# A change to a kernel

A Trainium2 kernel in raw Bass. Each change is traced through the code before it is run; then its result is given, and at the end why.

## The inputs

From the reference program:

~~~python
kernel_name = 'mk_conv_seq_d1_conv_nchw256_r4_f70084'
_drawn_inputs = setup_inputs
def setup_inputs(seed: int=0):
    np.random.seed(seed)
    _w = jnp.asarray
    def _rec_inputs():
        import jax
        import jax.numpy as jnp
        _gk = jax.random.key(seed)
        x = -0.0002091 + 1 * jax.random.normal(jax.random.fold_in(_gk, 1), (32, 64, 56, 56), jnp.float32)
        return x
    x = _rec_inputs()
    def _L0_conv_setup():
        import jax, jax.numpy as jnp
        import numpy as np
        EPS = 1e-05
        def _conv3x3(x, w, stride=1):
            return jax.lax.conv_general_dilated(x, w, window_strides=(stride, stride), padding=((1, 1), (1, 1)), dimension_numbers=('NCHW', 'OIHW', 'NCHW'))
        def _bn(x, gamma, beta, mean, var):
            inv = gamma * jax.lax.rsqrt(var + EPS)
            return x * inv[None, :, None, None] + (beta - mean * inv)[None, :, None, None]
        key = jax.random.key(seed)
        ks = jax.random.split(key, 11)
        N, C, H, W = (32, 64, 56, 56)
        x = jax.random.normal(ks[0], (N, C, H, W), dtype=jnp.float32)
        fan = C * 9
        w1 = jax.random.normal(ks[1], (C, C, 3, 3), dtype=jnp.float32) / np.sqrt(fan)
        w2 = jax.random.normal(ks[2], (C, C, 3, 3), dtype=jnp.float32) / np.sqrt(fan)
        g1 = jax.random.uniform(ks[3], (C,), dtype=jnp.float32, minval=0.5, maxval=1.5)
        b1 = jax.random.normal(ks[4], (C,), dtype=jnp.float32) * 0.1
        m1 = jax.random.normal(ks[5], (C,), dtype=jnp.float32) * 0.1
        v1 = jax.random.uniform(ks[6], (C,), dtype=jnp.float32, minval=0.5, maxval=1.5)
        g2 = jax.random.uniform(ks[7], (C,), dtype=jnp.float32, minval=0.5, maxval=1.5)
        b2 = jax.random.normal(ks[8], (C,), dtype=jnp.float32) * 0.1
        m2 = jax.random.normal(ks[9], (C,), dtype=jnp.float32) * 0.1
        v2 = jax.random.uniform(ks[10], (C,), dtype=jnp.float32, minval=0.5, maxval=1.5)
        return {'x': x, 'w1': w1, 'g1': g1, 'b1': b1, 'm1': m1, 'v1': v1, 'w2': w2, 'g2': g2, 'b2': b2, 'm2': m2, 'v2': v2}
    _L0_conv_all = _L0_conv_setup()
    _L0_conv_in = {k: v for k, v in _L0_conv_all.items() if k in ('w1', 'g1', 'b1', 'm1', 'v1', 'w2', 'g2', 'b2', 'm2', 'v2')}
    del _L0_conv_all
    return {'x': x, 'L0_conv_w1': _L0_conv_in['w1'], 'L0_conv_g1': _L0_conv_in['g1'], 'L0_conv_b1': _L0_conv_in['b1'], 'L0_conv_m1': _L0_conv_in['m1'], 'L0_conv_v1': _L0_conv_in['v1'], 'L0_conv_w2': _L0_conv_in['w2'], 'L0_conv_g2': _L0_conv_in['g2'], 'L0_conv_b2': _L0_conv_in['b2'], 'L0_conv_m2': _L0_conv_in['m2'], 'L0_conv_v2': _L0_conv_in['v2']}
def setup_inputs(seed=0):
    import zlib
    import numpy as np
    out = dict(_drawn_inputs(seed))
    spreads = {}
    factors = {}
    for name, (base, spread) in spreads.items():
        noise = np.random.default_rng([zlib.crc32(name.encode()), seed]).standard_normal(out[name].shape)
        drawn = base * np.exp(spread * noise) if base else spread * noise
        out[name] = jnp.asarray(drawn.astype(out[name].dtype))
    for name, factor in factors.items():
        out[name] = (out[name] * factor).astype(out[name].dtype)
    return out
~~~

## The kernel

This version passes the check below. Lines that stand in the diff are not repeated here, as marked.

~~~python
from contextlib import ExitStack
import concourse.bass as bass
from concourse import mybir
F32 = mybir.dt.float32
F32R = mybir.dt.float32r
ALU = mybir.AluOpType
ACT = mybir.ActivationFunctionType
EPS = 1e-5
XBUFS = 2
ROWS, COLUMNS = 56, 56
TBUFS = 4
OUTER = {1: {3: 0, 0: 1}, 2: {3: 0, 0: 1}}
WARM_UP = 5
EVEN, ODD, SUM_T1, SUM_T2 = range(4)
def residual_block(nc, x, w1, w2, params, out):
    N, _, C, _ = x.shape
    H, W = ROWS, COLUMNS
    P = 2 * C
# ... lines 19 to 57 stand in the diff
        psum = ctx.enter_context(nc.psum_tensor("psum", [P, 2, 4, 512], F32))
        x_in = [sem(f"x_in{i}") for i in range(XBUFS)]
        w_in = {1: sem("w1_in"), 2: sem("w2_in")}
        bn_in = sem("bn_in")
        mat_zeroed = sem("mat_zeroed")
        zeroed = sem("zeroed")
        bits_set = sem("bits_set")
        var_ready = sem("var_ready")
        std_ready = sem("std_ready")
        inv_ready = sem("inv_ready")
        bn_step = {1: sem("bn_step1"), 2: sem("bn_step2")}
        scale_ready = {1: sem("scale1_ready"), 2: sem("scale2_ready")}
        bias_ready = sem("bias_ready")
        prep = {1: sem("prep1"), 2: sem("prep2")}
        outer_taps = {1: sem("outer_taps1"), 2: sem("outer_taps2")}
# ... lines 73 to 84 stand in the diff
        joined = {1: sem("joined1"), 2: sem("joined2")}
        outer = {1: sem("outer1"), 2: sem("outer2")}
        hidden_ready = sem("hidden_ready")
        out_ready = sem("out_ready")
        stored = [sem("stored_a"), sem("stored_b")]
        x_rows = x.rearrange("n p c r -> n (p c) r")
        out_rows = out.rearrange("n p c s (h r) -> n (p c) h s r", h=2)
        hid_data = hidden[:, 0:2 * (HPLANE + 1)].rearrange("p (s r) -> p s r", s=2)[:, :, 0:NP * (WQ + 1)] \
            .rearrange("p s (r c) -> p s r c", c=WQ + 1)
        hid_cols = hidden[:, 0:2 * HPLANE].rearrange("p (s r) -> p s r", s=2)[:, :, 0:NP * (WQ + 1)] \
            .rearrange("p s (r c) -> p s r c", c=WQ + 1)
        def wait(eng, semaphore, value):
            if isinstance(value, int) and value <= 0:
                return
            eng.wait_ge(semaphore, value)
# ... lines 100 to 109 stand in the diff
        def there_is(s, image):
            return not isinstance(s, int) or 0 <= image < N
        X_BLOCKS = ((0, 0, 1, 0), (0, 1, 0, 0), (0, 1, 1, 1), (1, 0, 0, 1), (1, 0, 1, 2), (1, 1, 0, 2))
        HID_BLOCKS = ((0, 0, 0, 1), (0, 0, 1, 0), (0, 1, 0, 0), (1, 0, 1, 2), (1, 1, 0, 2), (1, 1, 1, 1))
        FILTERS = {"inner1": (1, slice(1, 3)), "outer1": (1, slice(0, 4, 3)), "all2": (2, slice(0, 4))}
        def chain(eng, semaphore):
            done = [0]
            def after(ins):
                done[0] += 1
                ins.then_inc(semaphore, 1)
                eng.wait_ge(semaphore, done[0])
            return after
        def double_inner_filters(eng, conv, after):
            w, g, total = w_raw[conv], g_t[conv], g_sum[conv]
            after(eng.tensor_tensor(total[:], w[:, :, 0, :], w[:, :, 2, :], ALU.add))
            eng.tensor_tensor(g[:, 1], total[:], w[:, :, 1, :], ALU.add)
            after(eng.tensor_tensor(g[:, 2], total[:], w[:, :, 1, :], ALU.subtract))
        def double_outer_filters(conv):
            nc.scalar.wait_ge(w_in[conv], 16)
            nc.scalar.activation(g_t[conv][:, 0], w_raw[conv][:, :, 0, :], ACT.Copy, scale=2.0)
            nc.scalar.activation(g_t[conv][:, 3], w_raw[conv][:, :, 2, :], ACT.Copy,
                                 scale=-2.0).then_inc(outer_taps[conv], 1)
        def fill_matrix(copy, which, blocks):
            conv, filters = FILTERS[which]
            for far, ki, mo, kh in blocks:
                half = slice(ki * C, ki * C + C)
                ins = copy(wmat[conv][half, filters, far, mo * C:mo * C + C], g_t[conv][half, filters, kh, :])
            ins.then_inc(mat_filled[which], 1)
        def scale_matrix(eng, which):
            conv, filters = FILTERS[which]
            eng.wait_ge(mat_filled[which], 1)
            eng.wait_ge(scale_ready[conv], 1)
            part = wmat[conv][:, filters].rearrange("p i f (s c) -> p i (f s) c", c=C)
            row = inv[:, 2 + (conv - 1) * C:2 + conv * C]
            scale = row.unsqueeze(1).unsqueeze(1).broadcast_to((P, part.shape[1], 4, C))
            eng.tensor_tensor(part, part, scale, ALU.mult).then_inc(mat_ready[which], 1)
        def high_weights(which):
            conv, part = FILTERS[which]
            nc.scalar.wait_ge(mat_ready[which], 1)
            nc.scalar.activation(w_hi[conv][:, part], wmat[conv][:, part], ACT.Copy).then_inc(whi_ready[which], 1)
        def low_weights(eng, which):
            conv, part = FILTERS[which]
            eng.wait_ge(whi_ready[which], 1)
            eng.tensor_tensor(w_lo[conv][:, part], wmat[conv][:, part], w_hi[conv][:, part].bitcast(F32),
                              ALU.subtract).then_inc(wlo_ready[which], 1)
        def newton_step(eng, after, part):
            after(eng.tensor_tensor(tmp[:, part], inv[:, part], inv[:, part], ALU.mult))
# ... lines 157 to 178 stand in the diff
        def load(eng, n, k):
            eng.dma_start(x_sb[:, k % XBUFS, :], x_rows[n]).then_inc(x_in[k % XBUFS], 16)
        block = ctx.enter_context(nc.Block())
        @block.sync
        def _(sp):
# ... lines 184 to 211 stand in the diff
            after(pool.tensor_tensor(inv[:, row], inv[:, row], bn[:, 8 + C:8 + 2 * C], ALU.mult))
            pool.tensor_scalar(inv[:, row], inv[:, row], 0.5, None, ALU.mult).then_inc(scale_ready[2], 1)
            scale_matrix(pool, "inner1")
            scale_matrix(pool, "outer1")
            after = chain(pool, prep[2])
# ... lines 217 to 229 stand in the diff
            nc.vector.reciprocal(inv[:, 2 + C:], inv[:, 2 + C:]).then_inc(inv_ready, 1)
            dve.wait_ge(inv_ready, 1)
            newton_step(dve, after, part)
            nc.vector.tensor_tensor(inv[:, 0:2], inv[:, 0:2], bn[:, 0:2], ALU.mult)
            after(nc.vector.tensor_tensor(inv[:, row], inv[:, row], bn[:, 8:8 + C], ALU.mult))
# ... lines 235 to 252 stand in the diff
                nc.vector.tensor_tensor(x_part(x_lo, k, places), full,
                                        x_part(x_hi, k, places).bitcast(F32),
                                        ALU.subtract).then_inc(xlo_ready[which], 1)
            def join(conv, n, half, before):
                r0, r1 = (HALF1, HALF2)[conv - 1][half]
                width = (r1 - r0) * WQ
                dve.wait_ge(z_ready[conv], 2 * n + half + 1)
                dve.wait_ge(inner[conv], 2 * (2 * n + half) + 2)
                wait(dve, *((hidden_ready if before[0] == 1 else out_ready), 2 * before[1] + half + 1))
                t1 = psum[:, half, SUM_T1, 0:width].unsqueeze(1).broadcast_to((P, 2, width))
                nc.vector.tensor_tensor(psum[:, half, EVEN:ODD + 1, 0:width], t1, z[:, half, :, 0:width],
                                        ALU.add).then_inc(joined[conv], 1)
# ... lines 265 to 277 stand in the diff
                nc.vector.tensor_tensor(t_outer[:, :, rows], hid_cols[:, :, rows, 0:WQ],
                                        hid_cols[:, :, rows, 1:WQ + 1], ALU.subtract).then_inc(th_ready["outer"], 1)
            def split_hidden(which, n, b, half=None):
                full, hi, lo = hidden_parts(which, b, half)
                dve.wait_ge(hhi_ready[which], n + 1 + (half or 0))
                nc.vector.tensor_tensor(lo, full, hi.bitcast(F32), ALU.subtract).then_inc(hlo_ready[which], 1)
            def step(s, k):
                ahead, now, last = there_is(s, s + 1), there_is(s, s), there_is(s, s - 1)
                ka, kl = (k + 1) % 4, (k + 3) % 4
                if is_step(s, N):
# ... lines 288 to 300 stand in the diff
                if there_is(s, s - 2):
                    join(2, s - 2, 1, before_conv2(s - 2))
                if last:
                    sum_hidden(s - 1)
                    difference_hidden(s - 1)
# ... lines 306 to 321 stand in the diff
                    low_weights(dve, "inner1")
                if ahead:
                    split_x("inner", s + 1, ka)
                if last:
                    join(2, s - 1, 0, before_conv2(s - 1))
                if is_step(s, -1):
                    low_weights(dve, "outer1")
                if ahead:
                    split_x("outer", s + 1, ka)
# ... lines 331 to 337 stand in the diff
            act.wait_ge(var_ready, 1)
            nc.scalar.activation(inv[:], var[:], ACT.Sqrt).then_inc(std_ready, 1)
            def copy(to, taps):
                return nc.scalar.activation(to, taps, ACT.Copy)
            double_outer_filters(1)
            act.wait_ge(outer_taps[1], 1)
            act.wait_ge(mat_zeroed, 1)
            fill_matrix(copy, "outer1", X_BLOCKS)
            double_outer_filters(2)
# ... lines 347 to 353 stand in the diff
                j0, j1 = HALF2[half]
                width = (j1 - j0) * WQ
# ... lines 356 to 369 stand in the diff
                width = (r1 - r0) * WQ
                act.wait_ge(inner[conv], 2 * (2 * n + half) + 1)
                t2 = psum[:, half, SUM_T2, 0:width]
                nc.scalar.activation(z[:, half, 0, 0:width], t2, ACT.Identity, bias=bias[:, conv - 1:conv])
                nc.scalar.activation(z[:, half, 1, 0:width], t2, ACT.Identity, bias=bias[:, conv - 1:conv],
                                     scale=-1.0).then_inc(z_ready[conv], 1)
            def relu(rows, pairs, sums):
                return nc.scalar.activation(hid_data[rows, :, pairs, 0:WQ], sums[rows], ACT.Relu)
            def relu_hidden(n, half):
                k0, k1 = HALF1[half]
                act.wait_ge(outer[1], 2 * n + half + 1)
                wait(act, th_ready["outer"], n)
                src = psum[:, half, EVEN:ODD + 1, 0:(k1 - k0) * WQ].rearrange("p s (r q) -> p s r q", q=WQ)
                if half == 0:
                    relu(slice(0, C), 0, src[:, :, 0, :])
                    relu(slice(0, P), slice(1, k1), src[:, :, 1:, :]).then_inc(hidden_ready, 1)
                else:
                    end = k1 - k0 - 1
                    relu(slice(C, P), NP - 1, src[:, :, end, :])
                    relu(slice(0, P), slice(k0, NP - 1), src[:, :, 0:end, :]).then_inc(hidden_ready, 1)
            def relu_out(n, half):
                j0, j1 = HALF2[half]
                act.wait_ge(outer[2], 2 * n + half + 1)
                wait(act, stored[half], 16 * n)
                nc.scalar.activation(out_sb[:, half], psum[:, half, EVEN:ODD + 1, 0:(j1 - j0) * WQ],
                                     ACT.Relu).then_inc(out_ready, 1)
            def step(s, k):
                ahead, now, last = there_is(s, s + 1), there_is(s, s), there_is(s, s - 1)
# ... lines 398 to 409 stand in the diff
                    copy_sum(2, N - 1, 1)
                    return
                if is_step(s, 0):
                    act.wait_ge(prep[2], 2)
                    act.wait_ge(outer_taps[2], 1)
# ... lines 415 to 427 stand in the diff
                    copy_sum(1, s, 1)
                if last:
                    residual(s - 1, kl, 0)
                if there_is(s, s - 2):
                    relu_out(s - 2, 1)
                if last:
                    high_hidden("outer", s - 1, kl % 2)
                    copy_sum(2, s - 1, 0)
                    residual(s - 1, kl, 1)
                if is_step(s, 0):
                    high_weights("all2")
                if ahead:
                    high_x("inner", s + 1, ka)
                if is_step(s, -1):
                    high_weights("outer1")
                if now:
                    relu_hidden(s, 0)
                if ahead:
                    high_x("outer", s + 1, ka)
                if last:
                    copy_sum(2, s - 1, 1)
            run(act, step)
        @block.tensor
        def _(pe):
            def sum_products(conv, half, i, bank, passes, onto):
                r0, r1 = (HALF1, HALF2)[conv - 1][half]
                width = (r1 - r0) * WQ
                whole = 1 - half if conv == 1 else 0
# ... lines 456 to 493 stand in the diff
                                     start=True, stop=True).then_inc(bits_set, 1)
            for _ in range(WARM_UP):
                nc.tensor.matmul(psum[:, 1, ODD, 0:MAXN], hidden[:, 0:P], hidden[:, 0:MAXN],
                                 start=True, stop=True).then_inc(bits_set, 1)
            pe.wait_ge(wlo_ready["inner1"], 1)
            def step(s, k):
                now, last, store = there_is(s, s), there_is(s, s - 1), there_is(s, s - 2)
                if is_step(s, N):
                    for half in range(2):
                        outer_products(2, N - 2, k % 2, half)
                        inner_products_2(N - 1, half, half)
                    return
                for half in range(2):
                    if now:
                        pe.wait_ge(xlo_ready["inner"], s + 1)
                        wait(pe, joined[2], 2 * (s - 2) + half + 1)
                        for i, bank in ((2, SUM_T2), (1, SUM_T1)):
                            sum_products(1, half, i, bank, passes_of(1, i, k % 2), False).then_inc(inner[1], 1)
                    if store:
                        pe.wait_ge(hlo_ready["outer"], s if is_step(s, N + 1) else s - 1)
                        outer_products(2, s - 2, k % 2, half)
                if is_step(s, 1):
                    pe.wait_ge(wlo_ready["all2"], 1)
                for half in range(2):
                    if last:
                        inner_products_2(s - 1, half)
                    if is_step(s, 0):
                        pe.wait_ge(wlo_ready["outer1"], 1)
                    if now:
                        pe.wait_ge(xlo_ready["outer"], s + 1)
                        outer_products(1, s, k % 2, half)
            run(pe, step)
def kernel(**inputs):
    import numpy as np
    import concourse.bacc as bacc
    from concourse.bass_utils import run_bass_kernel_spmd
    given = {name: np.asarray(a) for name, a in inputs.items()}
    batch, channels, height, width = given["x"].shape
    planes = np.transpose(given["x"].reshape(batch, channels, height // 2, 2, width // 2, 2), (0, 3, 1, 5, 2, 4))
    even = np.pad(planes[:, :, :, 0], ((0, 0),) * 4 + ((0, 1),)).reshape(batch, 2, channels, -1)
    odd = np.pad(planes[:, :, :, 1], ((0, 0),) * 4 + ((1, 0),)).reshape(batch, 2, channels, -1)
    between = ((0, 0),) * 3
    arrays = {"x": np.concatenate([np.pad(even, between + ((0, 1),)), np.pad(odd, between + ((0, 3),))], axis=3)}
    for layer in (1, 2):
        w = np.transpose(given[f"L0_conv_w{layer}"], (1, 2, 3, 0))
        arrays[f"w{layer}"] = np.ascontiguousarray(np.concatenate([w, w]))
    columns = np.stack([given[f"L0_conv_{name}{layer}"] for name in "gvbm" for layer in (1, 2)], axis=1)
    columns = np.concatenate([columns, columns])
    row = np.concatenate([given[f"L0_conv_{name}{layer}"] for name in "gv" for layer in (1, 2)])
    arrays["params"] = np.concatenate([columns, np.broadcast_to(row, (len(columns), len(row)))], axis=1)
    nc = bacc.Bacc("TRN2", target_bir_lowering=False, num_devices=1)
    dram = {name: nc.dram_tensor(f"{name}_dram", a.shape, mybir.dt.from_np(a.dtype), kind="ExternalInput").ap()
             for name, a in arrays.items()}
    out = nc.dram_tensor("out_dram", (batch, 2, channels, 2, height * width // 4), F32, kind="ExternalOutput").ap()
    residual_block(nc, dram["x"], dram["w1"], dram["w2"], dram["params"], out)
    result = run_bass_kernel_spmd(nc, [{f"{name}_dram": a for name, a in arrays.items()}], core_ids=[0])
    found = result.results[0]["out_dram"].reshape(batch, 2, channels, 2, height // 2, width // 2)
    return np.ascontiguousarray(np.transpose(found, (0, 2, 4, 1, 5, 3))).reshape(batch, channels, height, width)
~~~

## The check

Each version is built for the chip and then run in the instruction-level simulator with its race detector on. The run must end, and the outputs must be finite and agree with the reference within bounds. A version can fail by a data race, a semaphore race, a deadlock, NaN or inf, wrong values, a read of memory that it has not written, or a refusal by the build. The simulator fills memory that was never written with NaN and refuses most reads of bytes that still belong to an earlier tile. The race detector takes semaphore waits and drains, with what follows from them, as order. Queue order serves between TensorE's matmuls and transposes, except in the row-tile case below; on another engine it does not order a compute instruction's write after an earlier compute instruction's read, whatever the distance. It also counts as data races, when nothing orders them, two engines on one PSUM bank and 32-partition quadrant, reads included; two matmuls from different row tiles of one tiling mode into one bank and quadrant; and two Pool instructions in which different Q7 cores both read or both write the same 16 partitions, the cores being counted from each operand's start partition. A wait on an engine's compute instruction covers its earlier compute instructions. Most reads of SBUF or PSUM bytes last written under another tensor's name are refused, padding included.

## Change 1, to the kernel above

~~~diff
--- before.py
+++ after.py
@@ -19,39 +19,44 @@
     NQ = H // 2
     NP = NQ + 1
     WQ = W // 2
-    assert P == 128 and N % 4 == 0
+    assert P == 128 and N % 4 == 0 and N > 8
     HALF1 = ((0, (NP + 1) // 2), ((NP + 1) // 2, NP))
     HALF2 = ((0, NQ // 2), (NQ // 2, NQ))
     MAXN = HALF1[0][1] * WQ
     HPLANE = NP * (WQ + 1) + 1
     XPLANE = NQ * (WQ + 1) + 1
+    RUN = NQ * (WQ + 1)
     with ExitStack() as ctx:
         def sb(name, shape, dt=F32):
             return ctx.enter_context(nc.sbuf_tensor(name, shape, dt))
         def sem(name):
             return ctx.enter_context(nc.semaphore(name))
         x_sb = sb("x_sb", [P, XBUFS, 2 * (XPLANE + 1)])
-        x_outer = sb("x_outer", [P, 2, NQ, WQ])
-        x_inner = sb("x_inner", [P, TBUFS, 2, NQ, WQ])
-        x_hi = sb("x_hi", [P, 2, 4, NQ + 2, WQ], F32R)
-        x_lo = sb("x_lo", [P, 2, 4, NQ + 2, WQ], F32R)
+        x_outer = sb("x_outer", [P, 2, 2, RUN])
+        x_inner = sb("x_inner", [P, TBUFS, 2, RUN])
+        x_hi = sb("x_hi", [P, 2, 4, NQ, WQ], F32R)
+        x_lo = sb("x_lo", [P, 2, 4, NQ, WQ], F32R)
         hidden = sb("hidden", [P, 2 * (HPLANE + 1)])
         t_inner = sb("t_inner", [P, 2, NP, WQ])
         t_outer = sb("t_outer", [P, 2, NP, WQ])
-        t1_hi = sb("t1_hi", [P, NP, WQ], F32R)
-        t1_lo = sb("t1_lo", [P, NP, WQ], F32R)
+        ti_hi = sb("ti_hi", [P, 2, NP, WQ], F32R)
+        ti_lo = sb("ti_lo", [P, 2, NP, WQ], F32R)
         h_hi = sb("h_hi", [P, 2, 2, NP, WQ], F32R)
         h_lo = sb("h_lo", [P, 2, 2, NP, WQ], F32R)
         z = sb("z", [P, 2, 2, MAXN])
         out_sb = sb("out_sb", [P, 2, 2, (NQ // 2) * WQ])
-        w_raw = {1: sb("w1_raw", [P, 3, 3, C]), 2: sb("w2_raw", [P, 3, 3, C])}
+        spare = {1: z[:].rearrange("p h s r -> p (h s r)"), 2: out_sb[:].rearrange("p h s r -> p (h s r)")}
+        def scratch(conv, at, kinds):
+            size = kinds * 3 * C
+            return spare[conv][:, at:at + size].rearrange("p (k h c) -> p k h c", k=kinds, h=3)
+        w_raw = {conv: scratch(conv, 0, 3) for conv in (1, 2)}
         bn = sb("bn", [P, 8 + 4 * C])
         var = sb("var", [P, 2 + 2 * C])
         inv = sb("inv", [P, 2 + 2 * C])
         tmp = sb("tmp", [P, 2 + 2 * C])
         bias = sb("bias", [P, 2])
-        g_t = {1: sb("g1_t", [P, 4, 3, C]), 2: sb("g2_t", [P, 4, 3, C])}
-        g_sum = {1: sb("g1_sum", [P, 3, C]), 2: sb("g2_sum", [P, 3, C])}
+        g_t = {conv: scratch(conv, 9 * C, 4) for conv in (1, 2)}
+        g_sum = {conv: scratch(conv, 21 * C, 1)[:, 0] for conv in (1, 2)}
         wmat = {1: sb("w1_mat", [P, 4, 2, P]), 2: sb("w2_mat", [P, 4, 2, P])}
         w_hi = {1: sb("w1_hi", [P, 4, 2, P], F32R), 2: sb("w2_hi", [P, 4, 2, P], F32R)}
         w_lo = {1: sb("w1_lo", [P, 4, 2, P], F32R), 2: sb("w2_lo", [P, 4, 2, P], F32R)}
@@ -73,12 +78,14 @@
         sets = ("inner1", "outer1", "all2")
         mat_filled, mat_ready, whi_ready, wlo_ready = (
             {which: sem(f"{what}_{which}") for which in sets} for what in ("filled", "mat", "whi", "wlo"))
-        tx_ready = {"inner": sem("tx_inner"), "outer": sem("tx_outer")}
+        negated = {"inner": sem("negated_inner"), "outer": sem("negated_outer")}
+        even_in = [sem(f"even_in{i}") for i in range(TBUFS)]
+        tx_ready = {which: [sem(f"tx_{which}{i}") for i in range(2)] for which in ("inner", "outer")}
         xhi_ready = {"inner": sem("xhi_inner"), "outer": sem("xhi_outer")}
         xlo_ready = {"inner": sem("xlo_inner"), "outer": sem("xlo_outer")}
-        th_ready = {"t1": sem("th_t1"), "t2": sem("th_t2"), "outer": sem("th_outer")}
-        hhi_ready = {"t1": sem("hhi_t1"), "outer": sem("hhi_outer")}
-        hlo_ready = {"t1": sem("hlo_t1"), "outer": sem("hlo_outer")}
+        th_ready = {"inner": sem("th_inner"), "outer": sem("th_outer")}
+        hhi_ready = {"inner": sem("hhi_inner"), "outer": sem("hhi_outer")}
+        hlo_ready = {"inner": sem("hlo_inner"), "outer": sem("hlo_outer")}
         inner = {1: sem("inner1"), 2: sem("inner2")}
         z_ready = {1: sem("z1_ready"), 2: sem("z2_ready")}
         res_ready = sem("res_ready")
@@ -100,10 +107,10 @@
         def run(eng, step):
             for s in (-1, 0, 1):
                 step(s, s % 4)
-            with eng.Fori(0, (N - 4) // 4) as turn:
+            with eng.Fori(0, (N - 8) // 4) as turn:
                 for k in range(4):
                     step(turn * 4 + (2 + k), (2 + k) % 4)
-            for s in range(N - 2, N + 2):
+            for s in range(N - 6, N + 2):
                 step(s, s % 4)
         def is_step(s, number):
             return isinstance(s, int) and s == number
@@ -157,22 +164,21 @@
             after(eng.tensor_tensor(tmp[:, part], tmp[:, part], var[:, part], ALU.mult))
             after(eng.tensor_scalar(tmp[:, part], tmp[:, part], -0.5, 1.5, ALU.mult, ALU.add))
             after(eng.tensor_tensor(inv[:, part], inv[:, part], tmp[:, part], ALU.mult))
-        def x_planes(k, step):
-            cells = x_sb[:, k % XBUFS, 0:2 * step].rearrange("p (s r) -> p s r", s=2)
-            return cells[:, :, 0:NQ * (WQ + 1)].rearrange("p s (j c) -> p s j c", c=WQ + 1)
-        def x_columns(k, parity):
-            return x_planes(k, XPLANE + 1)[:, parity, :, 0:WQ]
+        def runs(cells, first, step):
+            return cells[:, first:first + 2 * step].rearrange("p (s r) -> p s r", s=2)[:, :, 0:RUN]
         def x_full(which, k):
-            full, places = (x_outer[:], slice(0, 2)) if which == "outer" else (x_inner[:, k], slice(2, 4))
-            return full.rearrange("p s j q -> p s (j q)"), places
+            full, places = (x_outer[:, k % 2], slice(0, 2)) if which == "outer" else (x_inner[:, k], slice(2, 4))
+            return full.rearrange("p s (j c) -> p s j c", c=WQ + 1)[:, :, :, 0:WQ], places
         def x_part(t, k, places):
-            return t[:, k % 2, places, 1:NQ + 1, :].rearrange("p s j q -> p s (j q)")
+            return t[:, k % 2, places]
+        def until(n, k):
+            return (n - k % 2) * 8 + 16
         def hidden_rows(half):
             return slice(0, NP) if half is None else slice(*HALF1[half])
         def hidden_parts(which, b, half=None):
             rows = hidden_rows(half)
-            if which == "t1":
-                return t_inner[:, 0, rows], t1_hi[:, rows], t1_lo[:, rows]
+            if which == "inner":
+                return t_inner[:, :, rows], ti_hi[:, :, rows], ti_lo[:, :, rows]
             return t_outer[:, :, rows], h_hi[:, b, :, rows], h_lo[:, b, :, rows]
         def before_conv2(n):
             return (2, n - 1) if isinstance(n, int) and n == N - 1 else (1, n + 1)
@@ -184,28 +190,46 @@
             def store(n, half):
                 wait(sp, out_ready, 2 * n + half + 1)
                 sp.dma_start(out_rows[n][:, half], out_sb[:, half]).then_inc(stored[half], 16)
+            def load_even(n, k):
+                sp.dma_start(x_inner[:, k, 0], x_rows[n][:, 0:RUN]).then_inc(even_in[k], 16)
             sp.dma_start(bn[:], params).then_inc(bn_in, 16)
             load(sp, 0, 0)
-            sp.dma_start(w_raw[2][:], w2).then_inc(w_in[2], 16)
+            load_even(0, 0)
+            sp.dma_start(w_raw[2], w2).then_inc(w_in[2], 16)
+            load(sp, 1, 1)
+            load_even(1, 1)
+            sp.wait_ge(negated["outer"], 1)
+            load(sp, 2, 2)
+            load_even(2, 2)
             def step(s, k):
-                if not isinstance(s, int) or s + 2 < N:
-                    wait(sp, tx_ready["outer"], s + 3 - XBUFS)
-                    load(sp, s + 2, k + 2)
+                if not isinstance(s, int) or s + 4 < N:
+                    wait(sp, negated["outer"], s + 3)
+                    load(sp, s + 4, k + 4)
                 if there_is(s, s - 2):
                     store(s - 2, 0)
                     store(s - 2, 1)
+                if not isinstance(s, int) or 0 <= s < N - 3:
+                    wait(sp, res_ready, 2 * s)
+                    load_even(s + 3, (k + 3) % 4)
             run(sp, step)
             for half in range(2):
                 sp.wait_ge(stored[half], 16 * N)
         @block.gpsimd
         def _(pool):
             nc.gpsimd.memset(wmat[1][:], 0.0).then_inc(mat_zeroed, 1)
-            for t in (x_hi, x_lo):
-                for b in range(2):
-                    for row in (0, NQ + 1):
-                        nc.gpsimd.memset(t[:, b, :, row, :].bitcast(F32), 0.0).then_inc(zeroed, 1)
             nc.gpsimd.memset(hidden[:], 0.0).then_inc(zeroed, 1)
             nc.gpsimd.memset(wmat[2][:], 0.0).then_inc(mat_zeroed, 1)
+            def add_inner(n, k):
+                pool.wait_ge(even_in[k], (n - k) * (16 // TBUFS) + 16)
+                pool.wait_ge(negated["inner"], n + 1)
+                odd = x_rows[n][:, XPLANE + 1:XPLANE + 1 + RUN].unsqueeze(1).broadcast_to((P, 2, RUN))
+                pool.dma_start(x_inner[:, k], odd, accum_op=ALU.add).then_inc(tx_ready["inner"][k % 2], 16)
+            def add_outer(n, k):
+                pool.wait_ge(negated["outer"], n + 1)
+                pool.dma_start(x_outer[:, k % 2], runs(x_rows[n], 0, XPLANE),
+                               accum_op=ALU.add).then_inc(tx_ready["outer"][k % 2], 16)
+            add_inner(0, 0)
+            add_outer(0, 0)
             after, row = chain(pool, bn_step[2]), slice(2 + C, 2 + 2 * C)
             pool.wait_ge(inv_ready, 2)
             newton_step(pool, after, row)
@@ -217,13 +241,29 @@
             pool.wait_ge(w_in[2], 16)
             double_inner_filters(pool, 2, after)
             scale_matrix(pool, "all2")
-            low_weights(pool, "all2")
+            def step(s, k):
+                if is_step(s, 0):
+                    low_weights(pool, "all2")
+                if there_is(s, s + 2):
+                    add_inner(s + 2, (k + 2) % 4)
+                    add_outer(s + 2, (k + 2) % 4)
+            run(pool, step)
         @block.vector
         def _(dve):
             dve.wait_ge(w_in[1], 16)
             double_inner_filters(dve, 1, chain(dve, prep[1]))
             dve.wait_ge(mat_zeroed, 1)
             fill_matrix(nc.vector.tensor_copy, "inner1", X_BLOCKS)
+            def negate_x(n, k):
+                dve.wait_ge(x_in[k % XBUFS], until(n, k))
+                wait(dve, res_ready, 2 * (n - TBUFS) + 2)
+                cells = x_sb[:, k % XBUFS]
+                nc.vector.tensor_scalar(x_inner[:, k, 1], cells[:, 0:RUN], -1.0, None,
+                                        ALU.mult).then_inc(negated["inner"], 1)
+                wait(dve, xlo_ready["outer"], n - 1)
+                nc.vector.tensor_scalar(x_outer[:, k % 2], runs(cells, 1, XPLANE), -1.0, None,
+                                        ALU.mult).then_inc(negated["outer"], 1)
+            negate_x(0, 0)
             after, part, row = chain(dve, bn_step[1]), slice(0, 2 + C), slice(2, 2 + C)
             dve.wait_ge(std_ready, 1)
             nc.vector.reciprocal(inv[:, part], inv[:, part]).then_inc(inv_ready, 1)
@@ -235,18 +275,6 @@
             nc.vector.tensor_scalar(inv[:, row], inv[:, row], 0.5, None, ALU.mult).then_inc(scale_ready[1], 1)
             after(nc.vector.tensor_tensor(bias[:], bn[:, 6:8], inv[:, 0:2], ALU.mult))
             nc.vector.tensor_tensor(bias[:], bn[:, 4:6], bias[:], ALU.subtract).then_inc(bias_ready, 1)
-            def sum_x(n, k):
-                dve.wait_ge(x_in[k % XBUFS], (n - k % XBUFS) * (16 // XBUFS) + 16)
-                wait(dve, res_ready, 2 * (n - TBUFS) + 2)
-                nc.vector.tensor_tensor(x_inner[:, k, 0], x_columns(k, 0), x_columns(k, 1), ALU.add)
-            def difference_x(n, k):
-                nc.vector.tensor_tensor(x_inner[:, k, 1], x_columns(k, 1), x_columns(k, 0),
-                                        ALU.subtract).then_inc(tx_ready["inner"], 1)
-            def outer_x(n, k):
-                wait(dve, xlo_ready["outer"], n)
-                cells = x_planes(k, XPLANE)
-                nc.vector.tensor_tensor(x_outer[:], cells[:, :, :, 0:WQ], cells[:, :, :, 1:WQ + 1],
-                                        ALU.subtract).then_inc(tx_ready["outer"], 1)
             def split_x(which, n, k):
                 full, places = x_full(which, k)
                 dve.wait_ge(xhi_ready[which], n + 1)
@@ -265,13 +293,13 @@
             def sum_hidden(n, half=None):
                 rows = hidden_rows(half)
                 dve.wait_ge(hidden_ready, 2 * n + (2 if half is None else half + 1))
-                wait(dve, inner[2], 4 * n)
+                wait(dve, hlo_ready["inner"], n)
                 nc.vector.tensor_tensor(t_inner[:, 0, rows], hid_data[:, 0, rows, 0:WQ], hid_data[:, 1, rows, 0:WQ],
-                                        ALU.add).then_inc(th_ready["t1"], 1)
+                                        ALU.add)
             def difference_hidden(n, half=None):
                 rows = hidden_rows(half)
                 nc.vector.tensor_tensor(t_inner[:, 1, rows], hid_data[:, 1, rows, 0:WQ], hid_data[:, 0, rows, 0:WQ],
-                                        ALU.subtract).then_inc(th_ready["t2"], 1)
+                                        ALU.subtract).then_inc(th_ready["inner"], 1)
             def outer_hidden(n, half=None):
                 rows = hidden_rows(half)
                 wait(dve, hlo_ready["outer"], n)
@@ -288,13 +316,13 @@
                     sum_hidden(N - 1, 0)
                     difference_hidden(N - 1, 0)
                     outer_hidden(N - 1, 0)
+                    split_hidden("inner", N - 1, kl % 2, 0)
                     sum_hidden(N - 1, 1)
+                    difference_hidden(N - 1, 1)
                     join(2, N - 2, 1, before_conv2(N - 2))
-                    split_hidden("t1", N - 1, kl % 2, 0)
                     split_hidden("outer", N - 1, kl % 2, 0)
                     outer_hidden(N - 1, 1)
-                    difference_hidden(N - 1, 1)
-                    split_hidden("t1", N - 1, kl % 2, 1)
+                    split_hidden("inner", N - 1, kl % 2, 1)
                     join(2, N - 1, 0, before_conv2(N - 1))
                     split_hidden("outer", N - 1, kl % 2, 1)
                     return
@@ -306,16 +334,12 @@
                     outer_hidden(s - 1)
                 if now:
                     join(1, s, 0, (2, s - 2))
-                if ahead:
-                    sum_x(s + 1, ka)
-                if last:
-                    split_hidden("t1", s - 1, kl % 2)
-                if ahead:
-                    difference_x(s + 1, ka)
+                if there_is(s, s + 2):
+                    negate_x(s + 2, (k + 2) % 4)
+                if last:
+                    split_hidden("inner", s - 1, kl % 2)
                 if now:
                     join(1, s, 1, (2, s - 2))
-                if ahead:
-                    outer_x(s + 1, ka)
                 if last:
                     split_hidden("outer", s - 1, kl % 2)
                 if is_step(s, -1):
@@ -331,7 +355,7 @@
             run(dve, step)
         @block.scalar
         def _(act):
-            act.dma_start(w_raw[1][:], w1).then_inc(w_in[1], 16)
+            act.dma_start(w_raw[1], w1).then_inc(w_in[1], 16)
             act.wait_ge(bn_in, 16)
             nc.scalar.activation(var[:, 0:2], bn[:, 2:4], ACT.Copy, bias=EPS)
             nc.scalar.activation(var[:, 2:], bn[:, 8 + 2 * C:], ACT.Copy, bias=EPS).then_inc(var_ready, 1)
@@ -347,7 +371,7 @@
             high_weights("inner1")
             def high_x(which, n, k):
                 full, places = x_full(which, k)
-                act.wait_ge(tx_ready[which], n + 1)
+                act.wait_ge(tx_ready[which][k % 2], until(n, k))
                 wait(act, outer[1], 2 * (n - 1))
                 nc.scalar.activation(x_part(x_hi, k, places), full, ACT.Copy).then_inc(xhi_ready[which], 1)
             def residual(n, k, half):
@@ -356,14 +380,13 @@
                 before = before_conv2(n)
                 act.wait_ge(joined[before[0]], 2 * before[1] + half + 1)
                 for i, bank, share in ((0, SUM_T1, 0.5), (1, SUM_T2, -0.5)):
-                    ins = nc.scalar.activation(psum[:, half, bank, 0:width],
-                                               x_inner[:, k, i, j0:j1, :].rearrange("p j q -> p (j q)"),
-                                               ACT.Copy, scale=share)
+                    ins = nc.scalar.activation(psum[:, half, bank, 0:width].rearrange("p (j q) -> p j q", q=WQ),
+                                               x_full("inner", k)[0][:, i, j0:j1], ACT.Copy, scale=share)
                 ins.then_inc(res_ready, 1)
             def high_hidden(which, n, b, half=None):
                 full, hi, _ = hidden_parts(which, b, half)
                 act.wait_ge(th_ready[which], n + 1 + (half or 0))
-                wait(act, *((inner[2], 4 * n) if which == "t1" else (outer[2], 2 * (n - 1))))
+                wait(act, *((inner[2], 4 * n) if which == "inner" else (outer[2], 2 * (n - 1))))
                 nc.scalar.activation(hi, full, ACT.Copy).then_inc(hhi_ready[which], 1)
             def copy_sum(conv, n, half):
                 r0, r1 = (HALF1, HALF2)[conv - 1][half]
@@ -398,12 +421,12 @@
                 ka, kl = (k + 1) % 4, (k + 3) % 4
                 if is_step(s, N):
                     residual(N - 1, kl, 0)
-                    high_hidden("t1", N - 1, kl % 2, 0)
+                    high_hidden("inner", N - 1, kl % 2, 0)
                     relu_hidden(N - 1, 1)
                     high_hidden("outer", N - 1, kl % 2, 0)
                     relu_out(N - 2, 0)
                     copy_sum(2, N - 1, 0)
-                    high_hidden("t1", N - 1, kl % 2, 1)
+                    high_hidden("inner", N - 1, kl % 2, 1)
                     residual(N - 1, kl, 1)
                     high_hidden("outer", N - 1, kl % 2, 1)
                     relu_out(N - 2, 1)
@@ -415,13 +438,13 @@
                     act.wait_ge(mat_zeroed, 2)
                     fill_matrix(copy, "all2", HID_BLOCKS)
                     act.wait_ge(bias_ready, 1)
-                    act.wait_ge(zeroed, 9)
+                    act.wait_ge(zeroed, 1)
                 if last:
                     relu_hidden(s - 1, 1)
                 if now:
                     copy_sum(1, s, 0)
                 if last:
-                    high_hidden("t1", s - 1, kl % 2)
+                    high_hidden("inner", s - 1, kl % 2)
                 if there_is(s, s - 2):
                     relu_out(s - 2, 0)
                 if now:
@@ -456,38 +479,37 @@
                 todo = [(far, t, w) for far in (whole, 1 - whole) for t, w in passes]
                 for at, (far, t, w) in enumerate(todo):
                     j0, j1 = r0 + far, r1 + far
+                    skipped = 0
                     if conv == 1:
-                        j0, j1 = max(j0, 1), min(j1, NQ + 1)
+                        skipped = max(1 - j0, 0)
+                        j0, j1 = max(j0, 1) - 1, min(j1, NQ + 1) - 1
                     moving = t[:, j0:j1, :].rearrange("p r q -> p (r q)")
-                    first = (j0 - far - r0) * WQ
+                    first = skipped * WQ
                     ins = nc.tensor.matmul(psum[:, half, bank, first:first + (j1 - j0) * WQ],
                                            w[:, i, far, :], moving,
                                            start=not onto and at == 0, stop=at == len(todo) - 1,
                                            skip_group_check=onto)
                 return ins
             def passes_of(conv, i, b):
-                if (conv, i) == (2, 2):
-                    return ((t_inner[:, 1], wmat[2]),)
                 if conv == 1:
                     place = (OUTER[1] | {1: 2, 2: 3})[i]
                     hi, lo = x_hi[:, b, place], x_lo[:, b, place]
-                elif i == 1:
-                    hi, lo = t1_hi, t1_lo
+                elif i in (1, 2):
+                    hi, lo = ti_hi[:, i - 1], ti_lo[:, i - 1]
                 else:
                     hi, lo = h_hi[:, b, OUTER[2][i]], h_lo[:, b, OUTER[2][i]]
                 return (hi, w_hi[conv]), (hi, w_lo[conv]), (lo, w_hi[conv])
             def inner_products_2(n, half, more=0):
-                pe.wait_ge(th_ready["t2"], n + 1 + more)
+                pe.wait_ge(hlo_ready["inner"], n + 1 + more)
                 pe.wait_ge(res_ready, 2 * n + half + 1)
                 sum_products(2, half, 2, SUM_T2, passes_of(2, 2, 0), True).then_inc(inner[2], 1)
-                pe.wait_ge(hlo_ready["t1"], n + 1 + more)
                 sum_products(2, half, 1, SUM_T1, passes_of(2, 1, 0), True).then_inc(inner[2], 1)
             def outer_products(conv, n, b, half):
                 pe.wait_ge(joined[conv], 2 * n + half + 1)
                 for i, bank in ((0, EVEN), (3, ODD)):
                     ins = sum_products(conv, half, i, bank, passes_of(conv, i, b), True)
                 ins.then_inc(outer[conv], 1)
-            pe.wait_ge(zeroed, 9)
+            pe.wait_ge(zeroed, 1)
             for half in range(2):
                 for bank in (EVEN, ODD):
                     nc.tensor.matmul(psum[:, half, bank, 0:MAXN], hidden[:, 0:P], hidden[:, 0:MAXN],
~~~

### Trace

1. Hunks in order.
 - Layout: the assert needs N > 8 and RUN = 812 is added. x_outer gets two slots. x_inner is stored in runs of 29 columns. x_hi/x_lo lose their two pad rows. t1_* becomes ti_* with two planes. The filter scratch moves into `z` and `out_sb`.
 - Semaphores: `negated`, `even_in[4]` and `tx_ready[which][2]` are new, and the th/hhi/hlo "t1"/"t2" keys become "inner".
 - `run`: the loop count and tail change.
 - Helpers: `runs`, `x_full`, `x_part`, `until` and `hidden_parts`.
 - SP: new x loads and `load_even`.
 - Pool: pad memsets are removed, and accumulating DMAs and a step function are added.
 - DVE: `negate_x` replaces sum, difference and outer. `sum_hidden` waits and the last-step order change.
 - ACT: tx waits, residual views and `zeroed` 1.
 - PE: row arithmetic for the unpadded x_hi, and three passes for conv 2 filter 2.

2. Values. NQ=28, NP=29, WQ=28, XPLANE=813, and a row holds 1628. Even data is at 29j+c, with a zero in column 28. The odd plane begins at 813 with a zero first, so odd data starts at 814. `load_even` puts cells 0:812 in plane 0, and `negate_x` puts their negative in plane 1. The DMA adds cells 814:1626 to both planes, giving even+odd and odd-even as before. For outer, `runs(cells, 1, XPLANE)` slices 1:1627, negated, and the DMA adds the slice 0:1626. The result is cell minus next cell, the old expression. All ends are within 1628.

3. Do the scratch views fit? `z` has 2·2·15·28 = 1680 elements and `out_sb` has 1568. The scratch ends at 24·64 = 1536. SBUF total: x_outer +1680, x_inner +224, x_hi/x_lo -896, ti +1624, filters -3072 elements. It shrinks.

4. Can ACT's first write of `z` hit live filters? `copy_sum(1,0,0)` waits `inner[1]`. PE waited `wlo_ready["inner1"]`, which DVE increments after `fill_matrix`. ACT's own reads in the outer1 fill need more than queue order. They raise `mat_filled`, Pool raises `mat_ready["outer1"]`, and ACT waits for that in `high_weights("outer1")` at step -1. For `out_sb`, the first `relu_out` is at step 2, and ACT waits `mat_ready["all2"]` at step 0. That covers Pool's reads and, through `mat_filled["all2"]`, ACT's. Both views keep their tensor's name.

5. Loop. N=32 gives (32-8)/4 = 6 turns, s = 2..25, and the tail is 26..33 with s%4 matching. Inside the loop s+4 ≤ 29, so unguarded symbolic loads stay in range.

6. x_sb reuse. Load 2 waits negated outer 1. Step -1 loads image 3 into slot 7%2=1 after negated outer 2. Step s loads s+4 after image s+2 is negated, and the outer negate follows the inner one on DVE, so the wait covers both reads. `until(2,0)` = 32 and `until(3,3)` = 32 match second loads. The last load is image 31 at s=27.

7. x_inner slot reuse. `load_even(s+3)` waits `res_ready` 2s, meaning residual(s-1), the former owner of that slot. Residual waited `joined[1]`, which follows DVE's split of that image. At s=1 image 4 waits 2. `negate_x(4)` waits 2(4-4)+2 = 2, the same point. Even and negated planes are disjoint bytes. The even_in value for n=4, k=0 is 4·4+16 = 32.

8. Accumulating DMAs. The Trainium skill's DMA page says accumulate needs SWDGE and reads its destination before writing it, so earlier writes must have landed. `add_inner` waits full `even_in[k]` and `negated["inner"]` n+1; `add_outer` waits `negated["outer"]`. The source broadcast repeats only the source. The dtype is the same on both sides. Readers: ACT waits `tx_ready` at `until(n,k)`, and DVE reads after `xhi_ready`.

9. Could two adds share one tx semaphore in flight? add_inner(n+2) needs negate_x(n+2), issued in DVE step n after join(1,n,0). That needs `z_ready`, hence ACT past high_x(n), which waited the full count. For n=0: add 2 needs DVE step 0 after join(1,0,0), and ACT waited tx for image 0 in step -1. Outer also waits `xlo_ready["outer"]` n-1, meaning the split of n-2. That closes the x_outer slot reuse too, DVE's own read included.

10. Start-up cycles. Pool blocks on `mat_filled["all2"]` before its step -1, so add(1) is late. ACT reaches its step-0 fill needing image 0's adds (issued already), `mat_ready` of inner1 and outer1, prep[2], outer_taps[2] and mat_zeroed 2; it waits bias_ready and zeroed 1 after the fill. The fill frees Pool, which issues add(1) (negated 2 comes from DVE step -1). Pool then waits `whi_ready["all2"]`, issued by ACT after copy_sum(1,0,*), which needs image 0 only. ACT then waits tx for image 1, issued before that Pool wait. No cycle.

11. Steady cycle. In step s, DVE negate(s+2) needs load s+2 (SP step s-2) and residual(s-2) (ACT step s-1). ACT high_x(s+1) needs add(s+1) in Pool step s-1 and even(s+1) from SP step s-2. All lie behind.

12. PE rows, conv 1. Half 0, far 1: rows 0..14, first 0. Far 0: rows 0..13, skipped 1, first 28. Half 1, far 0: rows 14..27. Far 1: j 16..29 becomes rows 15..27, first 0. The start matmul uses far=whole (1, then 0), covering the full width each time. Pad rows are never read, so `zeroed` 1, the hidden memset, suffices.

13. Hidden path. `sum_hidden(n)` waits hlo inner n, after ACT's and DVE's reads of t_inner, and PE no longer reads it. ti_hi is rewritten after `inner[2]` 4n, and ti_lo follows through hhi. `th_ready["inner"]` rises after the difference, covering the sum. PE now waits hlo inner before both filters. Filter 2 reads w_hi/w_lo of all2, covered by `wlo_ready["all2"]` at step 1.

14. Last step. th inner goes N, N+1, and hlo inner the same. ACT's half-0 high copy needs th N. Then relu_hidden(N-1,1) frees DVE's sum of half 1, the join of N-2 and residual half 1. PE half 0 reads rows 0..14, exactly HALF1's first part. ACT half 1 comes after copy_sum(2,N-1,0), fed by PE half 0, so it clears.

15. Operands. The views [P,2,28,28] are four-dimensional, like those of `outer_hidden`. The residual source and PSUM view are both [P,14,28], written as fp32. The dynamic DRAM offset on Pool's accumulate DMA is issued from the engine the skill asks for.

16. Weighing: no fault was found. The riskiest new access is the accumulate into `x_inner[:, k]`, closed by the `even_in[k]` and `negated["inner"]` waits and, for readers, `tx_ready[which][k % 2]`. The residual doubt is builder handling of stepped slices on the scratch views. The forecast is a pass.

Verdict before the run: it passes the check (chance of passing: 84 in 100).

### Result

The version passed the check. It also gave the right result on a Trainium2 chip.

## Why change 1 passed

A near version failed with a semaphore race:

~~~text
SemaphoreRace: SP (I-60) increments semaphore 134:even_in0 from 16 to 32 and is not ordered after Pool (I-259)'s wait for it >= 16, which can be met by SP (I-54) (incremented it to 16) and also by this update: on hardware the wait may pass after either.
~~~

From that version to this one:

~~~diff
--- before.py
+++ after.py
@@ -80,5 +80,5 @@
             {which: sem(f"{what}_{which}") for which in sets} for what in ("filled", "mat", "whi", "wlo"))
         negated = {"inner": sem("negated_inner"), "outer": sem("negated_outer")}
-        even_in = [sem(f"even_in{i}") for i in range(2)]
+        even_in = [sem(f"even_in{i}") for i in range(TBUFS)]
         tx_ready = {which: [sem(f"tx_{which}{i}") for i in range(2)] for which in ("inner", "outer")}
         xhi_ready = {"inner": sem("xhi_inner"), "outer": sem("xhi_outer")}
@@ -192,5 +192,5 @@
                 sp.dma_start(out_rows[n][:, half], out_sb[:, half]).then_inc(stored[half], 16)
             def load_even(n, k):
-                sp.dma_start(x_inner[:, k, 0], x_rows[n][:, 0:RUN]).then_inc(even_in[k % 2], 16)
+                sp.dma_start(x_inner[:, k, 0], x_rows[n][:, 0:RUN]).then_inc(even_in[k], 16)
             sp.dma_start(bn[:], params).then_inc(bn_in, 16)
             load(sp, 0, 0)
@@ -221,5 +221,5 @@
             nc.gpsimd.memset(wmat[2][:], 0.0).then_inc(mat_zeroed, 1)
             def add_inner(n, k):
-                pool.wait_ge(even_in[k % 2], until(n, k))
+                pool.wait_ge(even_in[k], (n - k) * (16 // TBUFS) + 16)
                 pool.wait_ge(negated["inner"], n + 1)
                 odd = x_rows[n][:, XPLANE + 1:XPLANE + 1 + RUN].unsqueeze(1).broadcast_to((P, 2, RUN))
~~~

The likeliest break was the completion count of the even-plane loads, on which Pool's accumulating DMA relies. In the near version images 0 and 2 share `even_in[k % 2]`. SP issues `load_even(2, 2)` after only `sp.wait_ge(negated["outer"], 1)`, and neither that wait nor anything behind it depends on Pool's wait for image 0 or on the completion of `load_even(0, 0)`. The message reports this pair: a 16 to 32 increment of `even_in0` by SP (I-60), not ordered after Pool (I-259)'s wait for 16.

Here the semaphore is `even_in[k]`, one per `x_inner` slot. The next increment of `even_in[0]` comes from `load_even(4, 0)` at s=1, behind `wait(sp, res_ready, 2 * s)`, value 2. ACT's `residual(0, …)` raises that after `high_x` waited `tx_ready["inner"][0]`. The accumulating DMA raises that one, and Pool issued it after its wait. The wait value (n - k)·4 + 16 gives 16 for image 0 and 32 for image 4.

The deciding rule is in the message. The Trainium skill's DMA page gives the chip side: two DMAs in flight on one semaphore can fill each other's count, so each in-flight slot needs its own. The near version's effect on the chip was not run.

The trace in hindsight. Steps 7 to 9 decided it. Step 8 names the full `even_in[k]` wait, and step 7 has the order that keeps the count clean: "At s=1 image 4 waits 2", with the value 4·4 + 16 = 32. The trace tested overlap of counts only for the `tx` semaphores, in step 9. It never asked whether two even-plane loads could be in flight on one `even_in`, the fault of the near version, so that risk was closed by facts it wrote down and not by a test. The pass settles, for the build and simulator, step 16's doubt about stepped slices on the scratch views; the chip run gave the right result too.

To carry over. When a change adds DMA loads issued several images ahead, check for each completion semaphore that the next DMA to raise it is issued only after something that follows the consumer's wait for the previous count, or the completion of the DMAs which that wait counts; a buffer with four slots in flight had that order with one semaphore per slot and lacked it with one per pair.
